# A change to a kernel

A Trainium2 kernel in raw Bass for eight cores. Each change is traced through the code before it is run; then its result is given, and at the end why.

## The reference

~~~python
import numpy as np
import jax
import jax.numpy as jnp
def _softmax(x, axis=-1):
    return jax.nn.softmax(x, axis=axis)
def _gelu(x):
    return jax.nn.gelu(x, approximate=True)
def _silu(x):
    return jax.nn.silu(x)
def _sigmoid(x):
    return jax.nn.sigmoid(x)
def _layernorm(x, axis=-1, eps=1e-5):
    m = jnp.mean(x, axis=axis, keepdims=True)
    v = jnp.var(x, axis=axis, keepdims=True)
    return (x - m) / jnp.sqrt(v + eps)
def _scatter_add(tgt, idx, src, axis=0):
    return tgt.at[idx].add(src)
def _segment_sum(src, seg, n):
    return jax.ops.segment_sum(src, seg, n)
kernel_name = 'mk_rec_standalone_d1_rec_55a00e'
def setup_inputs(seed: int = 0):
    np.random.seed(seed)
    _w = jnp.asarray
    def _rec_inputs():
        import jax
        import jax.numpy as jnp
        _rk = jax.random.key(seed)
        r_emb_inputs = 7.22013e-05 + 1.00017 * jax.random.normal(jax.random.fold_in(_rk, 1), (4096, 16, 256), jnp.float32)
        return r_emb_inputs
    r_emb_inputs = _rec_inputs()
    def _L0_rec_setup():
        import jax, jax.numpy as jnp
        import numpy as np
        NUM_FIELDS = 16
        EMBED = 256
        BATCH = 2048
        NUM_PAIRS = NUM_FIELDS * (NUM_FIELDS - 1) // 2
        key = jax.random.key(seed)
        k1, k2, k3 = jax.random.split(key, 3)
        emb_inputs = jax.random.normal(k1, (BATCH, NUM_FIELDS, EMBED), dtype=jnp.float32)
        bound = 1.0 / np.sqrt(NUM_PAIRS)
        weight = jax.random.uniform(k2, (NUM_PAIRS, EMBED, EMBED), dtype=jnp.float32, minval=-bound, maxval=bound)
        bias = jax.random.uniform(k3, (NUM_PAIRS, EMBED), dtype=jnp.float32, minval=-bound, maxval=bound)
        return {'emb_inputs': emb_inputs, 'weight': weight, 'bias': bias}
    _L0_rec_all = _L0_rec_setup()
    _L0_rec_in = {k: v for k, v in _L0_rec_all.items() if k in ('weight', 'bias', )}
    del _L0_rec_all
    return {
        "r_emb_inputs": r_emb_inputs,
        "L0_rec_weight": _L0_rec_in["weight"],
        "L0_rec_bias": _L0_rec_in["bias"],
    }
def reference(r_emb_inputs, L0_rec_weight, L0_rec_bias):
    import jax
    import jax.numpy as jnp
    def _L0_rec_ref(emb_inputs, weight, bias):
        import jax, jax.numpy as jnp
        import numpy as np
        NUM_FIELDS = 16
        EMBED = 256
        BATCH = 2048
        NUM_PAIRS = NUM_FIELDS * (NUM_FIELDS - 1) // 2
        row_idx, col_idx = np.triu_indices(NUM_FIELDS, k=1)
        p = emb_inputs[:, row_idx]
        q = emb_inputs[:, col_idx]
        out = jnp.einsum('bpe,pef->bpf', p, weight) * q + bias
        return out
    y = _L0_rec_ref(r_emb_inputs, L0_rec_weight, L0_rec_bias)
    return y
_drawn_inputs = setup_inputs
def setup_inputs(seed=0):
    import zlib
    import numpy as np
    out = dict(_drawn_inputs(seed))
    spreads = {}
    factors = {}
    for name, (base, spread) in spreads.items():
        noise = np.random.default_rng([zlib.crc32(name.encode()), seed]).standard_normal(out[name].shape)
        drawn = base * np.exp(spread * noise) if base else spread * noise
        out[name] = jnp.asarray(drawn.astype(out[name].dtype))
    for name, factor in factors.items():
        out[name] = (out[name] * factor).astype(out[name].dtype)
    return out
~~~

## The kernel

This version passes the check below.

~~~python
from contextlib import ExitStack
import concourse.bass as bass
from concourse import mybir
from concourse.alu_op_type import AluOpType as ALU
F32 = mybir.dt.float32
F32R = mybir.dt.float32r
BF16 = mybir.dt.bfloat16
ACT_IDENTITY = mybir.ActivationFunctionType.Identity
CORES = 8
P = 128
BATCH, FIELDS, EMBED = 4096, 16, 256
ROWS = BATCH // CORES
HALVES = EMBED // P
ALL = slice(0, HALVES)
ALL_ROWS = slice(0, ROWS)
PAIRS = [(i, j) for i in range(FIELDS) for j in range(i + 1, FIELDS)]
HEAD_ROWS = 4
BLOCK_ROWS = 7
WALK = [(i, j) for i in range(HEAD_ROWS) for j in range(i + 1, HEAD_ROWS)]
WALK += [(i, j) for j in range(HEAD_ROWS, FIELDS) for i in range(min(j, BLOCK_ROWS))]
WALK += [(i, j) for i in range(BLOCK_ROWS, FIELDS) for j in range(i + 1, FIELDS)]
N = len(WALK)
OUT_INDEX = [PAIRS.index(pair) for pair in WALK]
FIRST_AS_ROW = [min(n for n, (i, _) in enumerate(WALK) if i == row) for row in range(FIELDS - 1)]
FIRST_USE = [min(n for n, pair in enumerate(WALK) if field in pair) for field in range(FIELDS)]
DUO = 2
RAW_SLOTS = 8
WEIGHT_SLOTS = 6
SPLIT_SLOTS = 8
PSUM_SLOTS = 4
PRODUCT_SLOTS = 3
RESULT_SLOTS = 6
assert N % DUO == RAW_SLOTS % DUO == WEIGHT_SLOTS % DUO == 0
HEAD = RAW_SLOTS
W_PIECES = [(0, 1, slice(k, k + 1)) for k in range(HALVES)] + [(n, n + 1, ALL) for n in range(1, HEAD)]
HEAD_PIECES = len(W_PIECES)
W_PIECES += [(n, n + DUO, ALL) for n in range(HEAD, N, DUO)]
W_PIECES_DONE = [max(m for m, (a, b, _) in enumerate(W_PIECES) if a <= n < b) + 1 for n in range(N)]
DUO_SEMS = RAW_SLOTS // DUO
SPLIT_LEAD = 4
VECTOR_PIECES = sum(first < SPLIT_LEAD for first, _, _ in W_PIECES)
FIRST_LOADS = [(False, 1), (False, 2), (True, 1), (False, 3), (False, 4), (True, 2), (False, 5)]
SECOND_LOADS = [(True, 3), (False, 6), (False, 7)]
W_LOADS = [(first - 1, False, m) for m, (first, _, _) in enumerate(W_PIECES) if first >= HEAD]
X_LOADS = [(min(FIRST_USE[j] + 1, FIRST_AS_ROW[j] - 1 if j < FIELDS - 1 else N), True, j)
           for j in range(HEAD_ROWS, FIELDS)]
LOADS = sorted(W_LOADS + X_LOADS)
LOAD_LEAD = 9
LAST = N - 1
UNITS = [(n, ALL, ALL_ROWS) for n in range(LAST - 1)]
UNITS += [(LAST - 1, slice(h, h + 1), ALL_ROWS) for h in range(HALVES)] + [(LAST, slice(0, 1), ALL_ROWS)]
CHUNKS = [(LAST, slice(1, 2), slice(r, r + ROWS // 2)) for r in range(0, ROWS, ROWS // 2)]
ALL_UNITS = UNITS + CHUNKS
CHUNK_SLOTS = [u % RESULT_SLOTS for u in range(len(UNITS), len(ALL_UNITS))]
WARM_UP = 19
WARM_COLUMNS = 256
def w_splits(n):
    return [m for m, (first, _, _) in enumerate(W_PIECES)
            if (0 < first < SPLIT_LEAD if n is None else first - SPLIT_LEAD == n)]
def x_splits(n):
    return [row for row in range(1, FIELDS - 1)
            if (FIRST_AS_ROW[row] < SPLIT_LEAD if n is None else FIRST_AS_ROW[row] - SPLIT_LEAD == n)]
def w_at(piece, slots):
    first, end, k = piece
    return slice(first % slots, first % slots + end - first), k
def stores_into(slot, units):
    return sum(u % RESULT_SLOTS == slot for u in range(units))
def bilinear_interactions(nc, x_first, x, w_first, w_head, weight, bias, out):
    with ExitStack() as ctx:
        def sb(name, shape, dt):
            return ctx.enter_context(nc.sbuf_tensor(name, shape, dt))
        def sem(name):
            return ctx.enter_context(nc.semaphore(name))
        w_raw = sb("w_raw", [P, RAW_SLOTS, HALVES, EMBED], F32)
        w_hi = sb("w_hi", [P, WEIGHT_SLOTS, HALVES, EMBED], F32R)
        w_lo = sb("w_lo", [P, WEIGHT_SLOTS, HALVES, EMBED], F32R)
        x_raw = sb("x_raw", [P, FIELDS, HALVES, ROWS], F32)
        x_hi = sb("x_hi", [P, SPLIT_SLOTS, HALVES, ROWS], F32R)
        x_lo = sb("x_lo", [P, SPLIT_SLOTS, HALVES, ROWS], F32R)
        product = sb("product", [P, PRODUCT_SLOTS, HALVES, ROWS], F32)
        result = sb("result", [P, RESULT_SLOTS, HALVES, ROWS], F32)
        chunk_product = sb("chunk_product", [P, len(CHUNKS), ROWS // 2], F32)
        bias_sb = sb("bias_sb", [P, N, HALVES], F32)
        table = sb("table", [P, 1], F32)
        xw = ctx.enter_context(nc.psum_tensor("xw", [P, PSUM_SLOTS, HALVES, ROWS], F32))
        head_w_loaded = [sem(f"head_w_loaded{m}") for m in range(HEAD_PIECES)]
        duo_loaded = [sem(f"duo_loaded{s}") for s in range(DUO_SEMS)]
        first_field_loaded = [sem(f"first_field_loaded{k}") for k in range(HALVES)]
        x_loaded = [sem(f"x_loaded{field}") for field in range(1, FIELDS)]
        bias_loaded = sem("bias_loaded")
        w_hi_made = sem("w_hi_made")
        vector_w_split = sem("vector_w_split")
        w_split = sem("w_split")
        first_x_hi_made = sem("first_x_hi_made")
        first_x_split = sem("first_x_split")
        head_x_hi_made = sem("head_x_hi_made")
        x_hi_made = sem("x_hi_made")
        x_split = sem("x_split")
        summed = sem("summed")
        multiplied = sem("multiplied")
        biased = sem("biased")
        chunk_multiplied = sem("chunk_multiplied")
        chunk_biased = sem("chunk_biased")
        stored = [sem(f"stored{s}") for s in range(RESULT_SLOTS)]
        ones = nc.const_aps.tensor(1.0, [P, WARM_COLUMNS], BF16)
        block = ctx.enter_context(nc.Block())
        def wait_w_split(engine, n):
            if W_PIECES_DONE[n] <= VECTOR_PIECES:
                engine.wait_ge(vector_w_split, W_PIECES_DONE[n])
            else:
                engine.wait_ge(w_split, W_PIECES_DONE[n] - VECTOR_PIECES)
        @block.sync
        def _(sp):
            def load_pair(n):
                sp.dma_start(w_raw[:, n], w_head[n - 1]).then_inc(head_w_loaded[n + HALVES - 1], 16)
            def load_duo(m):
                first, end, k = W_PIECES[m]
                duo = m - HEAD_PIECES
                wait_w_split(sp, end - 1 - RAW_SLOTS)
                slots, _ = w_at(W_PIECES[m], RAW_SLOTS)
                sp.dma_start(w_raw[:, slots], weight[duo]).then_inc(duo_loaded[duo % DUO_SEMS], 16)
            def load_field(field):
                sp.dma_start(x_raw[:, field], x[field - 1]).then_inc(x_loaded[field - 1], 16)
            def load(loads):
                for _, is_field, index in loads:
                    if is_field:
                        load_field(index)
                    else:
                        load_duo(index)
            def store(u):
                n, halves, rows = ALL_UNITS[u]
                slot = u % RESULT_SLOTS
                sp.dma_start(out[OUT_INDEX[n], :, halves, rows], result[:, slot, halves, rows]
                             ).then_inc(stored[slot], 16)
            for k in range(HALVES):
                sp.dma_start(x_raw[:, 0, k], x_first[k]).then_inc(first_field_loaded[k], 16)
            for is_field, index in FIRST_LOADS:
                load_field(index) if is_field else load_pair(index)
            sp.dma_start(bias_sb[:], bias).then_inc(bias_loaded, 16)
            for is_field, index in SECOND_LOADS:
                load_field(index) if is_field else load_pair(index)
            load(due for due in LOADS if due[0] < LOAD_LEAD)
            for u, (n, halves, _) in enumerate(UNITS):
                if halves.start == 0:
                    load(due for due in LOADS if due[0] == n + LOAD_LEAD)
                sp.wait_ge(biased, u + 1)
                store(u)
            sp.wait_ge(chunk_biased, 1)
            store(len(UNITS))
            late = [slot for slot in range(RESULT_SLOTS) if slot not in CHUNK_SLOTS] + CHUNK_SLOTS
            for slot in late:
                sp.wait_ge(stored[slot], 16 * stores_into(slot, len(ALL_UNITS)))
        @block.vector
        def _(dve):
            def make_w_hi(m):
                if m < HEAD_PIECES:
                    dve.wait_ge(head_w_loaded[m], 16)
                else:
                    duo = m - HEAD_PIECES
                    dve.wait_ge(duo_loaded[duo % DUO_SEMS], 16 * (duo // DUO_SEMS + 1))
                raw, k = w_at(W_PIECES[m], RAW_SLOTS)
                split, _ = w_at(W_PIECES[m], WEIGHT_SLOTS)
                nc.vector.tensor_copy(w_hi[:, split, k], w_raw[:, raw, k]).then_inc(w_hi_made, 1)
            def make_w_lo(m):
                dve.wait_ge(w_hi_made, m + 1)
                raw, k = w_at(W_PIECES[m], RAW_SLOTS)
                split, _ = w_at(W_PIECES[m], WEIGHT_SLOTS)
                nc.vector.tensor_tensor(w_lo[:, split, k], w_raw[:, raw, k], w_hi[:, split, k].bitcast(F32),
                                        ALU.subtract).then_inc(vector_w_split, 1)
            def make_first_x_lo(k):
                dve.wait_ge(first_x_hi_made, k + 1)
                nc.vector.tensor_tensor(x_lo[:, 0, k], x_raw[:, 0, k], x_hi[:, 0, k].bitcast(F32),
                                        ALU.subtract).then_inc(first_x_split, 1)
            def make_x_hi(row):
                dve.wait_ge(x_loaded[row - 1], 16)
                nc.vector.tensor_copy(x_hi[:, row % SPLIT_SLOTS], x_raw[:, row]).then_inc(x_hi_made, 1)
            def make_x_lo(row):
                slot = row % SPLIT_SLOTS
                if row < HEAD_ROWS:
                    dve.wait_ge(head_x_hi_made, row)
                else:
                    dve.wait_ge(x_hi_made, row - HEAD_ROWS + 1)
                nc.vector.tensor_tensor(x_lo[:, slot], x_raw[:, row], x_hi[:, slot].bitcast(F32),
                                        ALU.subtract).then_inc(x_split, 1)
            for k in range(HALVES):
                make_w_hi(k)
                make_w_lo(k)
                make_first_x_lo(k)
            for m in w_splits(None):
                make_w_hi(m)
                make_w_lo(m)
                if m == VECTOR_PIECES - 2:
                    for row in x_splits(None):
                        make_x_lo(row)
            for u, (n, halves, rows) in enumerate(UNITS):
                _, j = WALK[n]
                dve.wait_ge(summed, u + 1)
                if n == FIRST_USE[j]:
                    dve.wait_ge(x_loaded[j - 1], 16)
                if u >= PRODUCT_SLOTS:
                    dve.wait_ge(biased, u - PRODUCT_SLOTS + 1)
                nc.vector.tensor_tensor(product[:, u % PRODUCT_SLOTS, halves, rows],
                                        xw[:, u % PSUM_SLOTS, halves, rows],
                                        x_raw[:, j, halves, rows], ALU.mult).then_inc(multiplied, 1)
                if halves.start > 0:
                    continue
                for row in x_splits(n):
                    if row >= HEAD_ROWS:
                        make_x_hi(row)
                for m in w_splits(n):
                    make_w_hi(m)
                for row in x_splits(n):
                    make_x_lo(row)
            for c, (n, halves, rows) in enumerate(CHUNKS):
                u = len(UNITS) + c
                _, j = WALK[n]
                half = halves.start
                dve.wait_ge(summed, u + 1)
                nc.vector.tensor_tensor(chunk_product[:, c], xw[:, u % PSUM_SLOTS, half, rows],
                                        x_raw[:, j, half, rows], ALU.mult).then_inc(chunk_multiplied, 1)
                dve.wait_ge(chunk_multiplied, c + 1)
                if c == 0:
                    dve.wait_ge(bias_loaded, 16)
                dve.wait_ge(stored[CHUNK_SLOTS[c]], 16 * stores_into(CHUNK_SLOTS[c], u))
                nc.vector.tensor_scalar(result[:, CHUNK_SLOTS[c], half, rows], chunk_product[:, c],
                                        bias_sb[:, n, half:half + 1], None, ALU.add).then_inc(chunk_biased, 1)
        @block.gpsimd
        def _(pool):
            def make_w_lo(m):
                pool.wait_ge(w_hi_made, m + 1)
                raw, k = w_at(W_PIECES[m], RAW_SLOTS)
                split, _ = w_at(W_PIECES[m], WEIGHT_SLOTS)
                nc.gpsimd.tensor_tensor(w_lo[:, split, k], w_raw[:, raw, k], w_hi[:, split, k].bitcast(F32),
                                        ALU.subtract).then_inc(w_split, 1)
            for n in range(N):
                for m in w_splits(n):
                    make_w_lo(m)
        @block.tensor
        def _(pe):
            def products(u, half, k, terms, start, stop):
                n, _, rows = ALL_UNITS[u]
                f = slice(half * P, (half + 1) * P)
                row = WALK[n][0] % SPLIT_SLOTS
                for t, (w, xs) in enumerate(terms):
                    done = nc.tensor.matmul(xw[:, u % PSUM_SLOTS, half, rows],
                                            w[:, n % WEIGHT_SLOTS, k, f], xs[:, row, k, rows],
                                            start=start and t == 0, stop=stop and t == len(terms) - 1)
                return done
            for _ in range(WARM_UP):
                nc.tensor.matmul(xw[:, PSUM_SLOTS - 1, 0, 0:WARM_COLUMNS], ones[:, 0:P], ones,
                                 start=True, stop=True)
            for k in range(HALVES):
                first, last = k == 0, k == HALVES - 1
                pe.wait_ge(first_x_hi_made, k + 1)
                pe.wait_ge(w_hi_made, k + 1)
                for half in range(HALVES):
                    products(0, half, k, [(w_hi, x_hi)], first, False)
                pe.wait_ge(vector_w_split, k + 1)
                for half in range(HALVES):
                    products(0, half, k, [(w_lo, x_hi)], False, False)
                pe.wait_ge(first_x_split, k + 1)
                for half in range(HALVES):
                    done = products(0, half, k, [(w_hi, x_lo)], False, last)
            done.then_inc(summed, 1)
            for u, (n, halves, rows) in enumerate(ALL_UNITS[1:], 1):
                row = WALK[n][0]
                if row > 0 and n == FIRST_AS_ROW[row] and halves.start == 0:
                    pe.wait_ge(x_split, row)
                if halves.start == 0 and W_PIECES_DONE[n] != W_PIECES_DONE[n - 1]:
                    wait_w_split(pe, n)
                if u >= PSUM_SLOTS:
                    pe.wait_ge(multiplied, u - PSUM_SLOTS + 1)
                for half in range(halves.start, halves.stop):
                    for k in range(HALVES):
                        done = products(u, half, k, [(w_lo, x_hi), (w_hi, x_lo), (w_hi, x_hi)],
                                        k == 0, k == HALVES - 1)
                done.then_inc(summed, 1)
        @block.scalar
        def _(act):
            def make_x_hi(row):
                act.wait_ge(x_loaded[row - 1], 16)
                for k in range(HALVES):
                    made = nc.scalar.activation(x_hi[:, row % SPLIT_SLOTS, k], x_raw[:, row, k], ACT_IDENTITY)
                made.then_inc(head_x_hi_made, 1)
            for k in range(HALVES):
                act.dma_start(w_raw[:, 0, k], w_first[k]).then_inc(head_w_loaded[k], 16)
            nc.scalar.activation(table[:], nc.const_aps.tensor(0.0, [P, 1], F32), ACT_IDENTITY)
            for k in range(HALVES):
                act.wait_ge(first_field_loaded[k], 16)
                nc.scalar.activation(x_hi[:, 0, k], x_raw[:, 0, k], ACT_IDENTITY).then_inc(first_x_hi_made, 1)
            for row in x_splits(None):
                make_x_hi(row)
            act.wait_ge(bias_loaded, 16)
            for u, (n, halves, rows) in enumerate(UNITS):
                for row in x_splits(n):
                    if row < HEAD_ROWS:
                        make_x_hi(row)
                act.wait_ge(multiplied, u + 1)
                if u >= RESULT_SLOTS:
                    act.wait_ge(stored[u % RESULT_SLOTS], 16 * (u // RESULT_SLOTS))
                for half in range(halves.start, halves.stop):
                    added = nc.scalar.activation(result[:, u % RESULT_SLOTS, half, rows],
                                                 product[:, u % PRODUCT_SLOTS, half, rows], ACT_IDENTITY,
                                                 bias=bias_sb[:, n, half:half + 1])
                added.then_inc(biased, 1)
            n, halves, rows = CHUNKS[-1]
            act.wait_ge(chunk_biased, len(CHUNKS))
            act.dma_start(out[OUT_INDEX[n], :, halves, rows], result[:, CHUNK_SLOTS[-1], halves, rows]
                          ).then_inc(stored[CHUNK_SLOTS[-1]], 16)
def build_program():
    nc = bass.Bass("TRN2", target_bir_lowering=False)
    x_first = nc.dram_tensor("x_first", (HALVES, P, ROWS), F32, kind="ExternalInput").ap()
    x = nc.dram_tensor("x", (FIELDS - 1, P, HALVES, ROWS), F32, kind="ExternalInput").ap()
    w_first = nc.dram_tensor("w_first", (HALVES, P, EMBED), F32, kind="ExternalInput").ap()
    w_head = nc.dram_tensor("w_head", (HEAD - 1, P, HALVES, EMBED), F32, kind="ExternalInput").ap()
    weight = nc.dram_tensor("weight", ((N - HEAD) // DUO, P, DUO, HALVES, EMBED), F32, kind="ExternalInput").ap()
    bias = nc.dram_tensor("bias", (P, N, HALVES), F32, kind="ExternalInput").ap()
    out = nc.dram_tensor("out", (N, P, HALVES, ROWS), F32, kind="ExternalOutput").ap()
    bilinear_interactions(nc, x_first, x, w_first, w_head, weight, bias, out)
    return nc
def kernel(r_emb_inputs, L0_rec_weight, L0_rec_bias):
    import numpy as np
    from concourse.bass_utils import run_bass_kernel_spmd
    x = np.asarray(r_emb_inputs).reshape(CORES, ROWS, FIELDS, HALVES, P).transpose(0, 2, 4, 3, 1)
    x_first = np.ascontiguousarray(x[:, 0].transpose(0, 2, 1, 3))
    x_rest = np.ascontiguousarray(x[:, 1:])
    w = np.asarray(L0_rec_weight)[OUT_INDEX].reshape(N, HALVES, P, EMBED)
    w_rest = w[HEAD:].reshape((N - HEAD) // DUO, DUO, HALVES, P, EMBED).transpose(0, 3, 1, 2, 4)
    b = np.asarray(L0_rec_bias)[OUT_INDEX].reshape(N, HALVES, P).transpose(2, 0, 1)
    shared = {"w_first": np.ascontiguousarray(w[0]), "w_head": np.ascontiguousarray(w[1:HEAD].transpose(0, 2, 1, 3)),
              "weight": np.ascontiguousarray(w_rest), "bias": np.ascontiguousarray(b)}
    nc = build_program()
    ran = run_bass_kernel_spmd(nc, [{"x_first": x_first[core], "x": x_rest[core], **shared} for core in range(CORES)],
                               core_ids=list(range(CORES)))
    result = np.empty((BATCH, N, EMBED), np.float32)
    for core in range(CORES):
        got = ran.results[core]["out"]
        result[core * ROWS:(core + 1) * ROWS].reshape(ROWS, N, HALVES, P)[:] = got.transpose(3, 0, 2, 1)
    return result
~~~

## The check

Each version is built for the chip and then run in the instruction-level simulator with its race detector on. The run must end, and the outputs must be finite and agree with the reference within bounds. A version can fail by a data race, a semaphore race, a deadlock, NaN or inf, wrong values, a read of memory that it has not written, or a refusal by the build. The simulator fills memory that was never written with NaN and refuses most reads of bytes that still belong to an earlier tile. The race detector takes semaphore waits and drains, with what follows from them, as order. Queue order serves between TensorE's matmuls and transposes, except in the row-tile case below; on another engine it does not order a compute instruction's write after an earlier compute instruction's read, whatever the distance. It also counts as data races, when nothing orders them, two engines on one PSUM bank and 32-partition quadrant, reads included; two matmuls from different row tiles of one tiling mode into one bank and quadrant; and two Pool instructions in which different Q7 cores both read or both write the same 16 partitions, the cores being counted from each operand's start partition. A wait on an engine's compute instruction covers its earlier compute instructions. Most reads of SBUF or PSUM bytes last written under another tensor's name are refused, padding included.

## Change 1, to the kernel above

~~~diff
--- before.py
+++ after.py
@@ -32,15 +32,18 @@
 RESULT_SLOTS = 6
 assert N % DUO == RAW_SLOTS % DUO == WEIGHT_SLOTS % DUO == 0
 HEAD = RAW_SLOTS
-W_PIECES = [(0, 1, slice(k, k + 1)) for k in range(HALVES)] + [(n, n + 1, ALL) for n in range(1, HEAD)]
+K_PAIRS = 3
+W_PIECES = [(n, n + 1, slice(k, k + 1)) for k in range(HALVES) for n in range(K_PAIRS)]
+K_PIECES = len(W_PIECES)
+W_PIECES += [(n, n + 1, ALL) for n in range(K_PAIRS, HEAD)]
 HEAD_PIECES = len(W_PIECES)
 W_PIECES += [(n, n + DUO, ALL) for n in range(HEAD, N, DUO)]
 W_PIECES_DONE = [max(m for m, (a, b, _) in enumerate(W_PIECES) if a <= n < b) + 1 for n in range(N)]
 DUO_SEMS = RAW_SLOTS // DUO
 SPLIT_LEAD = 4
 VECTOR_PIECES = sum(first < SPLIT_LEAD for first, _, _ in W_PIECES)
-FIRST_LOADS = [(False, 1), (False, 2), (True, 1), (False, 3), (False, 4), (True, 2), (False, 5)]
-SECOND_LOADS = [(True, 3), (False, 6), (False, 7)]
+FIRST_LOADS = [(True, 1), (False, 3), (False, 4), (True, 2)]
+SECOND_LOADS = [(False, 5), (True, 3), (False, 6), (False, 7)]
 W_LOADS = [(first - 1, False, m) for m, (first, _, _) in enumerate(W_PIECES) if first >= HEAD]
 X_LOADS = [(min(FIRST_USE[j] + 1, FIRST_AS_ROW[j] - 1 if j < FIELDS - 1 else N), True, j)
            for j in range(HEAD_ROWS, FIELDS)]
@@ -56,7 +59,7 @@
 WARM_COLUMNS = 256
 def w_splits(n):
     return [m for m, (first, _, _) in enumerate(W_PIECES)
-            if (0 < first < SPLIT_LEAD if n is None else first - SPLIT_LEAD == n)]
+            if (K_PAIRS <= first < SPLIT_LEAD if n is None else first - SPLIT_LEAD == n)]
 def x_splits(n):
     return [row for row in range(1, FIELDS - 1)
             if (FIRST_AS_ROW[row] < SPLIT_LEAD if n is None else FIRST_AS_ROW[row] - SPLIT_LEAD == n)]
@@ -112,7 +115,7 @@
         @block.sync
         def _(sp):
             def load_pair(n):
-                sp.dma_start(w_raw[:, n], w_head[n - 1]).then_inc(head_w_loaded[n + HALVES - 1], 16)
+                sp.dma_start(w_raw[:, n], w_head[n - K_PAIRS]).then_inc(head_w_loaded[K_PIECES + n - K_PAIRS], 16)
             def load_duo(m):
                 first, end, k = W_PIECES[m]
                 duo = m - HEAD_PIECES
@@ -134,6 +137,8 @@
                              ).then_inc(stored[slot], 16)
             for k in range(HALVES):
                 sp.dma_start(x_raw[:, 0, k], x_first[k]).then_inc(first_field_loaded[k], 16)
+                for n in range(1 - k, K_PAIRS):
+                    sp.dma_start(w_raw[:, n, k], w_first[k, n]).then_inc(head_w_loaded[k * K_PAIRS + n], 16)
             for is_field, index in FIRST_LOADS:
                 load_field(index) if is_field else load_pair(index)
             sp.dma_start(bias_sb[:], bias).then_inc(bias_loaded, 16)
@@ -182,10 +187,11 @@
                     dve.wait_ge(x_hi_made, row - HEAD_ROWS + 1)
                 nc.vector.tensor_tensor(x_lo[:, slot], x_raw[:, row], x_hi[:, slot].bitcast(F32),
                                         ALU.subtract).then_inc(x_split, 1)
-            for k in range(HALVES):
-                make_w_hi(k)
-                make_w_lo(k)
-                make_first_x_lo(k)
+            for m in range(K_PIECES):
+                make_w_hi(m)
+                make_w_lo(m)
+                if m % K_PAIRS == 0:
+                    make_first_x_lo(m // K_PAIRS)
             for m in w_splits(None):
                 make_w_hi(m)
                 make_w_lo(m)
@@ -251,29 +257,50 @@
                                  start=True, stop=True)
             for k in range(HALVES):
                 first, last = k == 0, k == HALVES - 1
-                pe.wait_ge(first_x_hi_made, k + 1)
-                pe.wait_ge(w_hi_made, k + 1)
-                for half in range(HALVES):
-                    products(0, half, k, [(w_hi, x_hi)], first, False)
-                pe.wait_ge(vector_w_split, k + 1)
-                for half in range(HALVES):
-                    products(0, half, k, [(w_lo, x_hi)], False, False)
-                pe.wait_ge(first_x_split, k + 1)
-                for half in range(HALVES):
-                    done = products(0, half, k, [(w_hi, x_lo)], False, last)
-            done.then_inc(summed, 1)
-            for u, (n, halves, rows) in enumerate(ALL_UNITS[1:], 1):
+                for n in range(K_PAIRS):
+                    m = k * K_PAIRS + n
+                    pe.wait_ge(first_x_hi_made, k + 1)
+                    pe.wait_ge(w_hi_made, m + 1)
+                    for half in range(HALVES):
+                        products(n, half, k, [(w_hi, x_hi)], first, False)
+                    pe.wait_ge(vector_w_split, m + 1)
+                    for half in range(HALVES):
+                        products(n, half, k, [(w_lo, x_hi)], False, False)
+                    pe.wait_ge(first_x_split, k + 1)
+                    for half in range(HALVES):
+                        done = products(n, half, k, [(w_hi, x_lo)], False, last)
+                    if last:
+                        done.then_inc(summed, 1)
+            for u, (n, halves, rows) in enumerate(ALL_UNITS[K_PAIRS:], K_PAIRS):
                 row = WALK[n][0]
-                if row > 0 and n == FIRST_AS_ROW[row] and halves.start == 0:
-                    pe.wait_ge(x_split, row)
-                if halves.start == 0 and W_PIECES_DONE[n] != W_PIECES_DONE[n - 1]:
-                    wait_w_split(pe, n)
                 if u >= PSUM_SLOTS:
                     pe.wait_ge(multiplied, u - PSUM_SLOTS + 1)
-                for half in range(halves.start, halves.stop):
-                    for k in range(HALVES):
-                        done = products(u, half, k, [(w_lo, x_hi), (w_hi, x_lo), (w_hi, x_hi)],
-                                        k == 0, k == HALVES - 1)
+                new_row = row > 0 and n == FIRST_AS_ROW[row] and halves.start == 0
+                if n < HEAD:
+                    pe.wait_ge(w_hi_made, W_PIECES_DONE[n])
+                    if new_row and row < HEAD_ROWS:
+                        pe.wait_ge(head_x_hi_made, row)
+                    for half in range(HALVES):
+                        for k in range(HALVES):
+                            products(u, half, k, [(w_hi, x_hi)], k == 0, False)
+                    wait_w_split(pe, n)
+                    for half in range(HALVES):
+                        for k in range(HALVES):
+                            products(u, half, k, [(w_lo, x_hi)], False, False)
+                    if new_row:
+                        pe.wait_ge(x_split, row)
+                    for half in range(HALVES):
+                        for k in range(HALVES):
+                            done = products(u, half, k, [(w_hi, x_lo)], False, k == HALVES - 1)
+                else:
+                    if new_row:
+                        pe.wait_ge(x_split, row)
+                    if halves.start == 0 and W_PIECES_DONE[n] != W_PIECES_DONE[n - 1]:
+                        wait_w_split(pe, n)
+                    for half in range(halves.start, halves.stop):
+                        for k in range(HALVES):
+                            done = products(u, half, k, [(w_lo, x_hi), (w_hi, x_lo), (w_hi, x_hi)],
+                                            k == 0, k == HALVES - 1)
                 done.then_inc(summed, 1)
         @block.scalar
         def _(act):
@@ -282,8 +309,7 @@
                 for k in range(HALVES):
                     made = nc.scalar.activation(x_hi[:, row % SPLIT_SLOTS, k], x_raw[:, row, k], ACT_IDENTITY)
                 made.then_inc(head_x_hi_made, 1)
-            for k in range(HALVES):
-                act.dma_start(w_raw[:, 0, k], w_first[k]).then_inc(head_w_loaded[k], 16)
+            act.dma_start(w_raw[:, 0, 0], w_first[0, 0]).then_inc(head_w_loaded[0], 16)
             nc.scalar.activation(table[:], nc.const_aps.tensor(0.0, [P, 1], F32), ACT_IDENTITY)
             for k in range(HALVES):
                 act.wait_ge(first_field_loaded[k], 16)
@@ -311,8 +337,8 @@
     nc = bass.Bass("TRN2", target_bir_lowering=False)
     x_first = nc.dram_tensor("x_first", (HALVES, P, ROWS), F32, kind="ExternalInput").ap()
     x = nc.dram_tensor("x", (FIELDS - 1, P, HALVES, ROWS), F32, kind="ExternalInput").ap()
-    w_first = nc.dram_tensor("w_first", (HALVES, P, EMBED), F32, kind="ExternalInput").ap()
-    w_head = nc.dram_tensor("w_head", (HEAD - 1, P, HALVES, EMBED), F32, kind="ExternalInput").ap()
+    w_first = nc.dram_tensor("w_first", (HALVES, K_PAIRS, P, EMBED), F32, kind="ExternalInput").ap()
+    w_head = nc.dram_tensor("w_head", (HEAD - K_PAIRS, P, HALVES, EMBED), F32, kind="ExternalInput").ap()
     weight = nc.dram_tensor("weight", ((N - HEAD) // DUO, P, DUO, HALVES, EMBED), F32, kind="ExternalInput").ap()
     bias = nc.dram_tensor("bias", (P, N, HALVES), F32, kind="ExternalInput").ap()
     out = nc.dram_tensor("out", (N, P, HALVES, ROWS), F32, kind="ExternalOutput").ap()
@@ -327,7 +353,8 @@
     w = np.asarray(L0_rec_weight)[OUT_INDEX].reshape(N, HALVES, P, EMBED)
     w_rest = w[HEAD:].reshape((N - HEAD) // DUO, DUO, HALVES, P, EMBED).transpose(0, 3, 1, 2, 4)
     b = np.asarray(L0_rec_bias)[OUT_INDEX].reshape(N, HALVES, P).transpose(2, 0, 1)
-    shared = {"w_first": np.ascontiguousarray(w[0]), "w_head": np.ascontiguousarray(w[1:HEAD].transpose(0, 2, 1, 3)),
+    shared = {"w_first": np.ascontiguousarray(w[:K_PAIRS].transpose(1, 0, 2, 3)),
+              "w_head": np.ascontiguousarray(w[K_PAIRS:HEAD].transpose(0, 2, 1, 3)),
               "weight": np.ascontiguousarray(w_rest), "bias": np.ascontiguousarray(b)}
     nc = build_program()
     ran = run_bass_kernel_spmd(nc, [{"x_first": x_first[core], "x": x_rest[core], **shared} for core in range(CORES)],
~~~

### Trace

1. The diff, in order.
   - Constants: `W_PIECES` now holds six single-half pieces for pairs 0 to 2, then pairs 3 to 7 whole, then the duos. The head load lists shrink.
   - `w_splits(None)`: its lower bound becomes `K_PAIRS`.
   - `load_pair`: new `w_head` index and semaphore index.
   - SP start: half-pair loads into `w_raw[:, n, k]`, incrementing `head_w_loaded[k * K_PAIRS + n]`.
   - Vector head: a loop over six pieces, with `make_first_x_lo` at m = 0 and 3. The following `w_splits(None)` loop is untouched.
   - TensorE: units 0 to 2 run k-outer. Units 3 to 7 are split into three terms with separate waits. Later units keep the old body.
   - ACT: one weight load instead of two.
   - Host and DRAM shapes: `w_first` is (2, 3, 128, 256) and `w_head` is (5, 128, 2, 256).

2. Piece numbering. m = 0, 1, 2 are k = 0 of pairs 0, 1, 2, and m = 3, 4, 5 are k = 1. m = 6 to 10 are pairs 3 to 7, so `HEAD_PIECES` = 11, and m = 11 is (8, 10). `W_PIECES_DONE` is 4, 5, 6, 7, 8, 9, 10, 11, 12, 12 for n = 0 to 9. `VECTOR_PIECES` counts first < 4: m = 0 to 6, that is 7. It was 5 before.

3. Do the loads cover every piece once? ACT loads (pair 0, k 0) on semaphore 0. SP with `range(1 - k, K_PAIRS)` loads pairs 1, 2 for k = 0 on semaphores 1, 2, and pairs 0, 1, 2 for k = 1 on 3, 4, 5. `load_pair(3)` uses semaphore 6 + 3 - 3 = 6 and `w_head[0]`, and `load_pair(7)` uses 10 and `w_head[4]`. Pairs 3, 4 are in `FIRST_LOADS` and 5, 6, 7 in `SECOND_LOADS`. The host slices `w[:K_PAIRS]` transposed to (k, n, P, E) and `w[K_PAIRS:HEAD]` to (n, P, k, E) match. Each semaphore takes one increment of 16, so that closes.

4. Does the first duo overwrite raw weights early? Piece (8, 10) fills raw slots 0 and 1, and `wait_w_split(sp, 1)` gives `vector_w_split` >= 5. Its increments come in order m = 0 to 4 from one engine, covering pieces 0, 1, 3, 4, which are all of pairs 0 and 1. The next duo waits for `W_PIECES_DONE[3]` = 7, all seven Vector pieces. The one after waits for pair 5, 9 - 7 = 2 on `w_split`, which is GpSimd's m = 8. These are ordered.

5. TensorE units 0 to 2. The pairs are (0, 1), (0, 2), (0, 3), all row 0, slot 0 of `x_hi`. The waits `w_hi_made` >= m + 1 and `vector_w_split` >= m + 1 match the Vector order. `xw[:, u, half]` spans 512 fp32, one 2 KiB bank, so each (unit, half) group has its own bank. The group starts only at k = 0 and stops at the last k = 1 term. The PSUM page of the Trainium skill says a start clears bits across that bank, so interleaving units over different banks loses nothing. Slot 3 holds the warm-up result, and unit 3 restarts it on the same engine. This closes.

6. Vector head. After m = 0 to 5, the loop runs `for m in w_splits(None)`, whose filter is now 3 <= first < 4, so the list is [6]. Inside stands the unchanged line `if m == VECTOR_PIECES - 2:`, guarding `make_x_lo` for `x_splits(None)`. Which m is that? 7 - 2 = 5. Does 5 occur in [6]? No. In the earlier code the list was [2, 3, 4] and the test value was 3, so it fired.

7. What is lost by that? `FIRST_AS_ROW` is 0 for row 0, 3 for row 1, 5 for row 2, 9 for row 3, 14 for row 4. `x_splits(None)` is [1]. `make_x_lo(1)` has no other place: `x_splits(n)` would need 3 - 4 = -1. So is `x_lo[:, 1]` written elsewhere before unit 3 reads it? Slot 1 is next used by row 9, far later, and `make_first_x_lo` writes slot 0 only. ACT's `make_x_hi(1)` still writes `x_hi` slot 1, and no engine writes `x_lo` slot 1 in this span.

8. Does TensorE reach that read, or stop first? Unit 3 is pair (1, 2), `new_row` true. It waits `w_hi_made` >= 7 (met by m = 6), `head_x_hi_made` >= 1 (met by ACT), and `vector_w_split` >= 7 (met). Then comes `pe.wait_ge(x_split, row)` with row = 1. After unit 1 the Vector engine runs `x_splits(1)` = [2], since 5 - 4 = 1. ACT makes the high part of row 2 at u = 1, so `head_x_hi_made` reaches 2, and `make_x_lo(2)` raises `x_split` to 1. The Vector engine's own `summed` waits there are for units 0 and 1, already finished, so nothing blocks this.

9. The wait is therefore met by row 2's increment. TensorE then issues `[(w_hi, x_lo)]` with `x_lo[:, 1, k, rows]`, bytes that no instruction has written. This is on every schedule, because no code path writes them earlier. With NaN fill, the product would put NaN in PSUM slot 3 and then into `product` and `result`.

10. What follows if the read were let through? Unit 5 is pair (2, 3) with row 2, and it waits `x_split` >= 2. The next increment is `make_x_lo(3)`, from `x_splits(5)` (9 - 4 = 5), placed after the Vector engine's multiply of unit 5, which needs `summed` >= 6. TensorE posts that only after unit 5's own wait. So a hang stands two units later.

11. Remaining places. GpSimd's first piece is m = 7 (pair 4), at `w_splits(0)`, waiting `w_hi_made` >= 8. `wait_w_split(pe, 4)` gives `w_split` >= 1, which matches. Weight slot 0 is rewritten for pair 6 after `summed` >= 3, past unit 0's reads. The new operands are of the same kinds as before, matmuls on float32r in SBUF and DMAs into SBUF, and no SBUF tensor grows.

12. Weighing. The fault met first is unit 3's read of `x_lo` slot 1, never written and certain on every schedule. The hang at unit 5 comes after it. NaN on the way is the same event seen through its value, so E is the close second and D the third. The forecast is a failure on a read of unwritten memory.

Verdict before the run: it reads memory that it has not written, or goes out of bounds (chance of passing: 2 in 100).

### Result

The version read memory that it had not written, or went out of bounds.

~~~text
RuntimeError: Attempt to read data for sbuf tensor x_lo (id: 11) accessed memory that's uninitialized
~~~

## Trying a fix

Steps 6 to 9 found this fault: the message's `x_lo` is unit 3's read of slot 1, because `VECTOR_PIECES - 2` is 5 while the loop visits only piece 6. The repair must make the test name piece 6, so that `make_x_lo(1)` runs before unit 0's multiply.

~~~diff
--- before.py
+++ after.py
@@ -196,5 +196,5 @@
                 make_w_hi(m)
                 make_w_lo(m)
-                if m == VECTOR_PIECES - 2:
+                if m == VECTOR_PIECES - 1:
                     for row in x_splits(None):
                         make_x_lo(row)
~~~

`VECTOR_PIECES - 1` is 6, so `make_x_lo(1)` runs once, after ACT's high part, and raises `x_split` first. Rows 2 and 3 then give counts 2 and 3, which units 5 and 9 wait for, so the hang goes too. ACT makes row 1's high part before its unit loop, so the new wait closes no cycle. The remaining risk is a hidden fault in the interleaved accumulation or slot reuse; the counts recounted for both agree. Chance of passing: 94 in 100.

The patched version passed the check.

The pass confirms that the unwritten read is gone and that unit 5's wait is met; the patched version was not run on a chip. The patch cures the fault and keeps all of the change. Row 1's low part stays ahead of unit 0's multiply, as before the change. "The repair must make the test name piece 6" is too strong: by the code, calling `make_x_lo(1)` after unit 0's multiply, before `make_x_lo(2)`, also serves.

## Why change 1 failed

A wait for at least a count does not tell whose increment met it. `x_split` >= r covers row r only while `make_x_lo(r)` is among the first r calls of `make_x_lo`. The rule comes from the code: the counts are row numbers, and one engine posts them in order.

Before the change the list was [2, 3, 4] and the test value 3, so the guard fired and row 1 supplied the first count.

A chip would be harmed too: stale bytes would enter unit 3, and by the code unit 5 would then wait for ever on `x_split` >= 2 (not run).

The trace in hindsight. The deciding steps 6 to 9 hold. Step 1 is loose on one point on which nothing rests: it says that the head load lists shrink, but only `FIRST_LOADS` does, from 7 entries to 4, while `SECOND_LOADS` grows from 3 to 4.

The failing run settles that the read happens; that it is of slot 1 rests on the code. Step 10's hang was not reached, because the run stopped at the read; by the code it follows from the same lost call. The patched version does not have it: row 2 brings `x_split` to 2 after unit 1's multiply, which needs nothing from unit 5.

To carry over. When a change renumbers pieces or narrows a list, re-evaluate every unchanged equality test on those indices, and see whose increment then meets a counting wait if the guarded call disappears.
